# A change to a kernel

A Trainium2 kernel in raw Bass. Each change is traced through the code before it is run; then its result is given, and at the end why.

## The inputs

From the reference program:

~~~python
kernel_name = 'mk_conv_seq_d2_conv_nchw256_e588f0'
~~~

The reference program's inputs, by name, type and shape:

~~~text
x: float32 [8, 256, 128, 128]
L0_conv_pw1_w: float32 [256, 256]
L0_conv_pw1_b: float32 [256]
L0_conv_fc1_w: float32 [512, 256]
L0_conv_fc1_b: float32 [512]
L0_conv_fc2_w: float32 [256, 512]
L0_conv_fc2_b: float32 [256]
L0_conv_off_w: float32 [6, 256]
L0_conv_off_b: float32 [6]
L0_conv_dw3: float32 [256, 1, 3, 3]
L0_conv_dw5: float32 [256, 1, 5, 5]
L0_conv_dw7: float32 [256, 1, 7, 7]
L0_conv_pw_w: float32 [256, 768]
L0_conv_pw_b: float32 [256]
L1_conv_w_in: float32 [16, 256]
L1_conv_w_out: float32 [256, 16]
~~~

## The kernel

This version passes the check below. Parts that the changes do not touch are left out, as marked.

~~~python
from contextlib import ExitStack
import numpy as np
import concourse.bass as bass
from concourse import mybir
F32 = mybir.dt.float32
F16 = mybir.dt.float16
ALU = mybir.AluOpType
ACT = mybir.ActivationFunctionType
AX = mybir.AxisListType
P = 128
B, C = 8, 256
KH = C // P
PIX = P * P
ROWS = 4
CHUNK = ROWS * P
NCH = P // ROWS
XSLOTS = 4
PAD = 3
YP = P + 2 * PAD
TAP_ROWS = [(0, 3), (-1, 3), (1, 3), (-2, 2), (2, 2), (-3, 1), (3, 1)]
TSLOTS = sum(k for _, k in TAP_ROWS)
TCOLS = TSLOTS * P
PERIOD = 8
VCH = 4
BL = 32
HALF = NCH // 2
CR = 4
NV = P // VCH
HID = 2 * C
M = 16
NBINS = 180
OUT3 = 3 * P
OHU = 16
NOH = P // OHU
PW_SCALE = 64.0
PW1_SCALE = 8.0
SATURATED = 16.63553
XQ = 3 * NCH
FD, FA = 37, 3
OFFSETS, SHIFTS = 24, 31
LP, LA, LD = 30, 22, 73
def build(nc, t):
    with ExitStack() as ctx:
        def sb(name, shape, dt=F32):
            return ctx.enter_context(nc.sbuf_tensor(name, shape, dt))
        def sem(name):
            return ctx.enter_context(nc.semaphore(name))
# ... lines 48 to 51 left out
        for name in names:
            src = t[name]
            k[name] = sb("k_" + name, list(src.shape), F16 if name == "band" else F32)
        bias_hl = sb("bias_hl", [BL + 1, CHUNK], F16)
        w1h = sb("w1h", [P, KH, C], F16)
        w1l = sb("w1l", [P, KH, C], F16)
        ones16 = sb("ones16", [P, P], F16)
        ones = sb("ones", [P, P])
        wo16 = sb("wo16", [3 * M, C], F16)
        wol = sb("wol", [3 * M, C], F16)
        zeros16 = sb("zeros16", [1, NBINS], F16)
        arena = sb("arena", [P, 2 * P * YP], F16)
        hT = [arena[:, i * P * YP:(i + 1) * P * YP].rearrange("p (c y) -> p c y", y=YP) for i in range(2)]
        work2 = sb("work2", [P, 2 * 2 * TCOLS + 4 * OUT3 * 2], F16)
        gst0 = 4 * TCOLS
        gst = [work2[:, gst0 + 2 * OUT3 * s:gst0 + 2 * OUT3 * (s + 1)].bitcast(F32) for s in range(4)]
        MP = M * P
        f1 = work2[:, 0:4 * MP].bitcast(F32).rearrange("p (m c) -> p m c", m=M)
        mag_a = work2[:, 0:2 * MP].bitcast(F32)
        mag_b = work2[:, 2 * MP:4 * MP].bitcast(F32)
        gn = work2[:, 0:8 * P].bitcast(F32).rearrange("p (i u) -> p i u", i=4)
        bins = work2[0:1, 4 * MP:4 * MP + 14 * (NBINS + 2)].bitcast(F32).rearrange("p (i b) -> p i b", i=7)
        b1row = work2[0:BL + 1, 0:2 * CHUNK].bitcast(F32)
        b1h = work2[0:BL + 1, 2 * CHUNK:3 * CHUNK]
        woT = work2[0:3 * M, 3 * CHUNK:3 * CHUNK + 2 * C].bitcast(F32)
        G = ROWS * OUT3
        work3 = sb("work3", [P, 8 * G], F16)
# ... lines 79 to 85 left out
        EARLY = P - 16
        assert t3 >= 2 * G and CR == 4
        FC = 2 * KH * HID
# ... lines 89 to 93 left out
        def temp(*shape):
            size = int(np.prod(shape))
            a = work5[:, at[0]:at[0] + 2 * size].bitcast(F32)
            at[0] += 2 * size
            return a.rearrange("p (a b) -> p a b", a=shape[0]) if len(shape) == 2 else a
# ... lines 99 to 111 left out
        yst = [sb(f"yst{s}", [P, KH, CHUNK]) for s in range(2)]
# ... lines 113 to 131 left out
        R = sb("R", [P, TSLOTS])
# ... lines 133 to 144 left out
        ps = [ctx.enter_context(nc.psum_tensor(f"ps{i}", [P, 512], F32)) for i in range(8)]
        g_dram = nc.dram_tensor("conv_out", [P, P, OUT3], F32, kind="Internal").ap()
        y_dram = nc.dram_tensor("block_out", [KH, P, PIX], F32, kind="Internal").ap()
        e_dram = nc.dram_tensor("enhanced", [2 * M, P, P], F16, kind="Internal").ap()
# ... lines 149 to 159 left out
        t_ready = sem("t_ready")
        conv_ready, conv_out = sem("conv_ready"), sem("conv_out")
        g_out = [sem(f"g_out{s}") for s in range(4)]
        g_in = [sem(f"g_in{s}") for s in range(2)]
        g_early = sem("g_early")
        gh_done, glo_done = sem("gh_done"), sem("glo_done")
        xb_done, pw_ready = sem("xb_done"), sem("pw_ready")
        y_out = [sem(f"y_out{s}") for s in range(2)]
        xp_ready, xp_out = sem("xp_ready"), sem("xp_out")
        oh_in = [sem(f"oh_in{i}") for i in range(2)]
        ms_done, hist_done = sem("ms_done"), sem("hist_done")
        fcw_in = sem("fcw_in")
        sum_step = sem("sum_step")
        l_pe, l_act, l_dve = sem("l_pe"), sem("l_act"), sem("l_dve")
        e_out, e_in = sem("e_out"), [sem(f"e_in{i}") for i in range(2)]
        mix_ready, mix_out = sem("mix_ready"), sem("mix_out")
        passed = {e: sem("passed_" + e) for e in ("sp", "pool", "act", "dve", "pe")}
        SETUP = 17
        CX, C2, CV, CS = XSLOTS, 2, 2 * VCH, 6
        XI = 16 * XQ // XSLOTS
        XI1 = 16 * NCH // XSLOTS
        YI = 16 * NCH
        J4 = NCH // 4
        VS = 3 * NV
        SS = 1 + 2 * NCH
        block = ctx.enter_context(nc.Block())
        @block.sync
        def _(sp):
            for name in names:
                sp.dma_start(k[name][:], t[name]).then_inc(consts_in, 16)
            sp.dma_start(b1row, t["b1row"]).then_inc(consts_in, 16)
            sp.dma_start(woT, t["woT"]).then_inc(consts_in, 16)
            def load_x(n, phase, j, s):
                sp.wait_ge(x_used, n * XQ + j * 4 + (phase * NCH + 1 + s))
                src = x_in_d[bass.ds(n, 1), :, :, bass.ds((j * 4 + s) * CHUNK, CHUNK)].rearrange("n h p x -> p (n h) x")
                sp.dma_start(xr[s][:], src).then_inc(x_in[s], 16)
            def phase_a(n, onehots):
                sp.wait_ge(pw_ready, n * NCH + C2)
                sp.sem_inc(passed["sp"], 1)
                sp.dma_start(fc1T, t["fc1T"]).then_inc(fcw_in, 16)
                sp.dma_start(fc2T, t["fc2T"]).then_inc(fcw_in, 16)
                with sp.Fori(0, J4 // 4) as jj:
                    for i in range(8):
                        load_x(n, 0, jj * 2 + i // 4, i % 4)
                        if onehots and i % 2 == 0:
                            load_onehot(n, jj, i // 2)
                with sp.Fori(J4 // 4, J4 // 2) as jj:
                    for i in range(8):
                        load_x(n, 0, jj * 2 + i // 4, i % 4)
                sp.wait_ge(hb_ready, n * NCH + (NCH + CX))
                sp.wait_ge(x_used, n * XQ + (CX + NCH))
                sp.sem_inc(passed["sp"], 1)
            def load_onehot(n, jj, i):
                sp.wait_ge(hist_done, (n - 1) * NOH + jj * 4 + (i + 1))
                sp.sem_inc(passed["sp"], 1)
                sp.dma_start(onehot[i % 2], t["onehot"][:, bass.ds((jj * 4 + i) * OHU, OHU), :]).then_inc(oh_in[i % 2], 16)
            def load_enhanced(j, i):
                px = bass.ds((j * 4 + 2 * i) * CHUNK, 2 * CHUNK)
                sp.dma_start(enh_in[i][0:2 * M, :], e_flat[:, px]).then_inc(e_in[i], 16)
                sp.dma_start(enh_in[i][2 * M:3 * M, :], e_flat[0:M, px]).then_inc(e_in[i], 16)
            def load_y(n, j, s):
                sp.wait_ge(x_used, n * XQ + j * 4 + (NCH + 1 + s))
                sp.sem_inc(passed["sp"], 1)
                sp.dma_start(xr[s][:], y_dram[:, :, bass.ds((j * 4 + s) * CHUNK, CHUNK)].rearrange("h p x -> p h x"))\
                    .then_inc(x_in[s], 16)
            def store_out(n, j, s):
                sp.wait_ge(x_used, n * XQ + j * 4 + (NCH + CX + 1 + s))
                sp.sem_inc(passed["sp"], 1)
                sp.dma_start(out_d[bass.ds(n - 1, 1), :, :, bass.ds((j * 4 + s) * CHUNK, CHUNK)]
                             .rearrange("n h p x -> p (n h) x"), yst[s % 2][:]).then_inc(y_out[s % 2], 16)
            def start_mix(n):
                for i in range(2):
                    sp.wait_ge(y_out[i], (n - 1) * YI + (YI // 2 + 16))
                    sp.sem_inc(passed["sp"], 1)
                for s in range(4):
# ... lines 235 to 237 left out
                sp.sem_inc(passed["sp"], 1)
# ... lines 239 to 241 left out
                sp.sem_inc(passed["sp"], 1)
                for i in range(2):
                    load_enhanced(0, i)
            def mix_group(n, j, s, more):
                store_out(n, j, s)
                if more:
                    load_y(n, j + 1, s)
                    if s % 2:
                        sp.wait_ge(mix_ready, (n - 1) * NCH + j * 4 + (s + 1))
                        sp.sem_inc(passed["sp"], 1)
                        load_enhanced(j + 1, s // 2)
            def conv_group(n, j, g):
                for s in range(4):
                    sp.wait_ge(conv_out, n * P + j * 16 + (4 * g + s + 1 + CR))
                    sp.dma_start(g_dram[bass.ds(j * 16 + (4 * g + s), 1)].rearrange("c y f -> (c y) f"), gst[s])\
                        .then_inc(g_out[s], 16)
            def phase_c(n, mix):
                if mix:
                    start_mix(n)
                with sp.Fori(0, J4 - 1) as j:
                    for g in range(4):
                        conv_group(n, j, g)
                        if mix:
                            mix_group(n, j, g, True)
                for g in range(4):
                    conv_group(n, J4 - 1, g)
                    if mix:
                        mix_group(n, J4 - 1, g, False)
                    if g == 1:
                        for s in range(4):
                            sp.wait_ge(g_out[s], n * (16 * P // 4) + 16 * (EARLY // 4 + 1))
                            sp.sem_inc(passed["sp"], 1)
                        sp.dma_start(gl[0].rearrange("p (y f) -> p y f", y=ROWS)[0:EARLY], g_dram[0:EARLY, 0:ROWS, :])\
                            .then_inc(g_early, 16)
            def phase_d(n):
                for s in range(4):
                    sp.wait_ge(g_out[s], n * (16 * P // 4) + 16 * (P // 4 + 1))
                sp.wait_ge(x_used, n * XQ + (CX + 2 * NCH))
                sp.sem_inc(passed["sp"], 1)
                def load_d(j, s):
                    load_g(j, s)
                    load_x(n, 2, j, s)
                def load_g(j, s):
                    sp.wait_ge(glo_done, n * NCH + j * 4 + (s + 1))
                    sp.sem_inc(passed["sp"], 1)
                    sp.dma_start(gl[s % 2].rearrange("p (y f) -> p y f", y=ROWS),
                                 g_dram[:, bass.ds((j * 4 + s) * ROWS, ROWS), :]).then_inc(g_in[s % 2], 16)
                def store_y(j, s):
                    sp.wait_ge(x_used, n * XQ + j * 4 + (s + 1 + 2 * NCH + CX))
                    sp.sem_inc(passed["sp"], 1)
                    sp.dma_start(y_dram[:, :, bass.ds((j * 4 + s) * CHUNK, CHUNK)].rearrange("h p x -> p h x"),
                                 yst[s % 2][:]).then_inc(y_out[s % 2], 16)
                sp.dma_start(gl[0].rearrange("p (y f) -> p y f", y=ROWS)[EARLY:P], g_dram[EARLY:P, 0:ROWS, :])\
                    .then_inc(g_in[0], 16)
                load_g(0, 1)
                load_x(n, 2, 0, 0)
                load_x(n, 2, 0, 1)
                with sp.Fori(0, J4 - 1) as j:
                    for s in range(4):
                        load_d(j + (s + 2) // 4, (s + 2) % 4)
                        store_y(j, s)
                for s in range(4):
                    if s < 2:
                        load_d(J4 - 1, s + 2)
                    store_y(J4 - 1, s)
            e_flat = e_dram.rearrange("m y x -> m (y x)")
            phase_a(0, False)
            for s in range(XSLOTS):
                sp.sem_inc(x_in[s], XI1)
            phase_c(0, False)
            phase_d(0)
            with sp.Fori(1, B) as n:
                phase_a(n, True)
                phase_c(n, True)
                phase_d(n)
            with sp.Fori(0, NOH // 4) as jj:
                for i in range(4):
# ... lines 319 to 325 left out
            for g in range(4):
                mix_group(B, J4 - 1, g, False)
            for s in range(2):
                sp.wait_ge(y_out[s], 16 + B * YI)
        @block.gpsimd
        def _(pool):
            PL = nc.gpsimd
            pool.sem_inc(glo_done, C2)
            pool.sem_inc(v_step, CS)
            for h in range(2):
                PL.memset(hT[h][:, :, 0:PAD], 0.0).then_inc(setup, 1)
                PL.memset(hT[h][:, :, PAD + P:YP], 0.0).then_inc(setup, 1)
            def phase_a(n):
                pool.wait_ge(fc_pe, n * 5 + 1)
                pool.sem_inc(passed["pool"], 1)
                PL.memset(relu_lo[:, :], 0.0).then_inc(sum_step, 1)
                with pool.Fori(0, NCH) as c:
                    for h in range(2):
                        if h == 0:
                            pool.wait_ge(hi_done, n * NCH + (c + 1))
                        else:
                            pool.wait_ge(lo_done, n * NCH + (c + 1 + C2))
                        pool.sem_inc(passed["pool"], 1)
                        pool.wait_ge(sum_step, n * SS + c * 2 + (1 + h))
                        PL.tensor_tensor(relu_lo[:, :].rearrange("p (y c) -> p y c", y=ROWS),
                                         relu_lo[:, :].rearrange("p (y c) -> p y c", y=ROWS),
                                         hT[h][:, :, bass.ds(c * ROWS + PAD, ROWS)].rearrange("p c y -> p y c"), ALU.add)\
                            .then_inc(sum_step, 1)
            def load_taps(n, c, i):
                pool.wait_ge(v_step, n * VS + c * 6 + (3 * i + 1))
                pool.sem_inc(passed["pool"], 1)
                pool.dma_start(vbase[i][:], t["taps"][:, bass.ds((c * 2 + i) * VCH, VCH), :, :]).then_inc(v_in[i], 16)
            def split_taps(n, c, i, more=True):
                step = n * VS + c * 6 + 3 * i
                if more:
                    load_taps(n, c + i, 1 - i)
                pool.wait_ge(v_in[i], n * (16 * NV // 2) + c * 16 + 16)
                pool.wait_ge(v_step, step + CS)
                pool.sem_inc(passed["pool"], 1)
                PL.tensor_tensor(vsum[:], vbase[i][:], shifts[:].unsqueeze(1).to_broadcast([P, VCH, TSLOTS, PERIOD]),
                                 ALU.add).then_inc(v_step, 1)
                pool.wait_ge(t_ready, n * P + c * (2 * VCH) + (i * VCH + CV - VCH))
                pool.wait_ge(v_step, step + CS + 1)
                pool.sem_inc(passed["pool"], 1)
                PL.tensor_copy(vhl[i][0][:], vsum[:]).then_inc(v_step, 1)
                pool.wait_ge(v_step, step + CS + 2)
                PL.tensor_tensor(vhl[i][1][:], vsum[:], vhl[i][0][:], ALU.subtract).then_inc(v_step, 1)
            def add_block(n, j, s):
                pool.wait_ge(mix_out, (n - 1) * NCH + j * 4 + (s + 1 + C2))
                pool.wait_ge(x_in[s], n * XI + j * 16 + (XI1 + 16))
                PL.tensor_tensor(yst[s % 2][:], yst[s % 2][:], xr[s][:], ALU.add).then_inc(x_used, 1)
            def phase_c(n, mix):
                load_taps(n, 0, 0)
                pool.wait_ge(fc_dve, n * FD + SHIFTS)
                pool.sem_inc(passed["pool"], 1)
                split_taps(n, 0, 0)
                split_taps(n, 0, 1)
                with pool.Fori(0, J4 - 1) as j:
                    for i in range(2):
                        split_taps(n, j * 2 + (i + 1), 0)
                        split_taps(n, j * 2 + (i + 1), 1)
                        if mix:
                            add_block(n, j, 2 * i)
                            add_block(n, j, 2 * i + 1)
                split_taps(n, NV // 2 - 1, 0)
                split_taps(n, NV // 2 - 1, 1, more=False)
                if mix:
                    for s in range(4):
                        add_block(n, J4 - 1, s)
            def phase_d(n):
                with pool.Fori(0, J4) as j:
                    for s in range(4):
                        pool.wait_ge(gh_done, n * NCH + j * 4 + (s + 1))
                        PL.tensor_tensor(glo[s % 2], gl[s % 2], gh[s % 2], ALU.subtract).then_inc(glo_done, 1)
            phase_a(0)
            phase_c(0, False)
            phase_d(0)
            with pool.Fori(1, B) as n:
                phase_a(n)
                phase_c(n, True)
                phase_d(n)
            with pool.Fori(0, J4) as j:
                for s in range(4):
                    add_block(B, j, s)
        @block.scalar
        def _(act):
            S = nc.scalar
            for s in range(4):
                act.sem_inc(g_out[s], 16)
            for s in range(2):
                act.sem_inc(y_out[s], 16)
# ... lines 417 to 422 left out
            def flat(ap):
                return ap.rearrange("p m c -> p (m c)")
            def high_input(n, j, s):
                act.wait_ge(x_in[s], n * XI + j * 16 + 16)
                for h in range(KH):
                    ins = S.activation(xh[s % 2][:, h, :], xr[s][:, h, :], ACT.Identity,
                                       accum_out=xs[:, h, bass.ds(j * 4 + s, 1)])
                ins.then_inc(xh_done, 1)
            def relu_chunk(n, j, s):
                g = s % 2
# ... lines 433 to 440 left out
            def phase_a(n):
                with act.Fori(0, J4 - 1) as j:
                    for s in range(4):
                        relu_chunk(n, j, s)
                        high_input(n, j + (s + 2) // 4, (s + 2) % 4)
                for s in range(4):
                    relu_chunk(n, J4 - 1, s)
                    if s < 2:
                        high_input(n, J4 - 1, s + 2)
            def phase_b(n):
                act.wait_ge(fc_dve, n * FD + OFFSETS)
                S.activation(offt[:, :], off[:, :], ACT.Tanh).then_inc(fc_act, 1)
                act.wait_ge(fc_act, n * FA + 1)
                S.activation(th[:, 0:3], offt[:, 0:3], ACT.Tanh, scale=0.5).then_inc(fc_act, 1)
                S.activation(th[:, 3:6], offt[:, 3:6], ACT.Tanh).then_inc(fc_act, 1)
            def mix_group(n, j, g):
                act.wait_ge(mix_ready, (n - 1) * NCH + j * 4 + (g + 1))
                act.wait_ge(y_out[g % 2], (n - 1) * YI + j * 32 + (YI // 2 + 16 * (g // 2 + 1)))
                for h in range(KH):
                    ins = S.copy(yst[g % 2][:, h, :], ps[4 + 2 * (g % 2) + h][:, :])
                ins.then_inc(mix_out, 1)
            def phase_c(n, mix):
                with act.Fori(0, J4) as j:
                    for g in range(4):
                        for s in range(4):
                            act.wait_ge(conv_ready, n * P + j * 16 + (4 * g + s + 1 + CR))
                            act.wait_ge(g_out[s], n * (16 * P // 4) + j * 64 + 16 * (g + 1))
                            S.copy(gst[s], ps[s][:, 0:OUT3]).then_inc(conv_out, 1)
                        if mix:
                            mix_group(n, j, g)
            def phase_d(n):
                act.wait_ge(g_early, n * 16 + 16)
                act.sem_inc(passed["act"], 1)
                with act.Fori(0, J4) as j:
                    for s in range(4):
                        g = s % 2
                        act.wait_ge(g_in[g], n * (16 * NCH // 2) + j * 32 + 16 * (s // 2 + 1))
                        act.wait_ge(pw_ready, n * NCH + j * 4 + (s + 1))
                        S.copy(gh[g], gl[g]).then_inc(gh_done, 1)
                        act.wait_ge(x_in[s], n * XI + j * 16 + (2 * XI1 + 16))
                        for h in range(KH):
                            S.activation(xr[s][:, h, :], xr[s][:, h, :], ACT.Identity,
                                         bias=k["pwb"][:, h:h + 1]).then_inc(xb_done, 1)
            def phase_e1(n):
                for g in range(0, 8, 2):
                    act.wait_ge(l_pe, n * LP + (g + 1))
                    S.copy(flat(f1[:, 2 * g:2 * g + 2, :]), ps[g % 4][:, :]).then_inc(l_act, 1)
                for g in range(4):
                    act.wait_ge(l_pe, n * LP + (9 + 2 * g))
                    S.copy(flat(f2[:, 0, 4 * g:4 * g + 4, :]), ps[4 + g % 2][:, :]).then_inc(l_act, 1)
            def magnitudes(n):
                act.wait_ge(l_act, n * LA + 8)
                act.wait_ge(l_pe, n * LP + 16)
                S.activation(mag_a, flat(f2[:, 0, :, :]), ACT.Square).then_inc(l_act, 1)
                act.wait_ge(l_dve, n * LD + 10)
                S.activation(mag_b, mag_a, ACT.Sqrt).then_inc(l_act, 1)
            def columns_back(n, g):
                act.wait_ge(l_pe, n * LP + (19 + g))
                S.copy(flat(f1[:, 2 * g:2 * g + 2, :]), ps[g % 4][:, :]).then_inc(l_act, 1)
            def rows_back(n):
                for g in range(4):
                    act.wait_ge(l_pe, n * LP + (27 + g))
                    S.copy(flat(enh_hl[:, 0, 4 * g:4 * g + 4, :]), ps[4 + g % 3][:, :]).then_inc(l_act, 1)
            high_input(0, 0, 0)
            high_input(0, 0, 1)
            phase_a(0)
            phase_b(0)
            phase_c(0, False)
            phase_d(0)
            phase_e1(0)
            with act.Fori(1, B) as n:
                high_input(n, 0, 0)
                high_input(n, 0, 1)
                magnitudes(n - 1)
                phase_a(n)
                for g in range(5):
                    columns_back(n - 1, g)
                phase_b(n)
                for g in range(5, 8):
                    columns_back(n - 1, g)
                rows_back(n - 1)
                phase_c(n, True)
                phase_d(n)
                phase_e1(n)
            magnitudes(B - 1)
            for g in range(8):
                columns_back(B - 1, g)
# ... lines 528 to 532 left out
        def _(dve):
            V = nc.vector
# ... lines 535 to 543 left out
            dve.wait_ge(setup, SETUP - 7)
            V.tensor_scalar(b1h, b1row, PW1_SCALE, None, ALU.mult).then_inc(setup, 1)
            V.tensor_scalar(w1h[:, :, :], k["w1T"][:], PW1_SCALE, None, ALU.mult).then_inc(setup, 1)
            dve.wait_ge(setup, SETUP - 5)
            V.tensor_copy(bias_hl[0:1, :], b1h[0:1, :]).then_inc(setup, 1)
# ... lines 549 to 555 left out
            def flat(ap):
                return ap.rearrange("p m c -> p (m c)")
            def histogram_piece(n, jj, i):
                piece = magm[:, bass.ds((jj * 4 + i) * OHU, OHU)]
                dve.wait_ge(hist_done, n * NOH + jj * 4 + (i + 1))
                V.tensor_copy(ms[i % 2][:, :, 0], piece).then_inc(ms_done, 1)
                dve.wait_ge(ms_done, n * (2 * NOH) + jj * 8 + (2 * i + 1))
                V.tensor_tensor(ms[i % 2][:, :, 1], piece, ms[i % 2][:, :, 0], ALU.subtract).then_inc(ms_done, 1)
            def low_input(n, j, s):
                dve.wait_ge(xh_done, n * NCH + j * 4 + (s + 1))
                V.tensor_tensor(xl[s % 2], xr[s][:], xh[s % 2], ALU.subtract).then_inc(x_used, 1)
# ... lines 567 to 576 left out
            def phase_a(n, enhance):
                if not enhance:
                    with dve.Fori(0, J4 // 2 - 1) as jj:
                        for i in range(8):
                            chunk(n, jj, i)
                    for i in range(8):
                        chunk(n, J4 // 2 - 1, i, more=i < 6)
                    return
                with dve.Fori(0, NOH // 4) as jj:
                    for i in range(8):
                        if i % 2 == 0:
                            histogram_piece(n - 1, jj, i // 2)
                        chunk(n, jj, i)
                for c in range(NCH // 2, NCH):
                    chunk(n, c // 8, c % 8, more=c < NCH - 2)
                    if c == HALF:
                        histogram_out(n - 1)
                    if c == HALF + 2:
                        smooth(n - 1)
                    if c == HALF + 3:
                        find_peaks(n - 1)
                    if c == HALF + 4:
                        candidates(n - 1)
                    if c == HALF + 5:
                        take_largest(n - 1, 0)
                    if c == HALF + 6:
                        take_largest(n - 1, 1)
                    if c == HALF + 7:
                        single_peak(n - 1)
                    if c == HALF + 10:
                        near_peak(n - 1, 0)
                    if c == HALF + 11:
                        near_peak(n - 1, 1)
                    if c == HALF + 12:
                        gain_map(n - 1)
                    if c >= HALF + 12:
                        apply_gain(n - 1, c - HALF - 12)
            def phase_b(n):
                steps = [0]
                def step(ins):
                    steps[0] += 1
                    ins.then_inc(fc_dve, 1)
                def fc(ins):
                    step(ins)
                    dve.wait_ge(fc_dve, n * FD + steps[0])
                def fc_products(i):
                    dve.wait_ge(fc_pe, n * 5 + (i + 1))
# ... lines 624 to 633 left out
                assert steps[0] == 8, steps
                dve.wait_ge(ha_out, n * NCH + (NCH + C2))
                fc(V.tensor_reduce(g2[:, 1:2], relu_hi[:, :], AX.X, ALU.add))
                fc_products(3)
# ... lines 638 to 675 left out
            def phase_c(n):
                dve.sem_inc(passed["dve"], 1)
                with dve.Fori(0, NV // 2) as c:
                    for i in range(2):
                        dve.wait_ge(v_step, n * VS + c * 6 + (3 * i + CS + 3))
                        for ci in range(VCH):
                            u = ci % CR
                            dve.wait_ge(conv_ready, n * P + c * (2 * VCH) + (i * VCH + ci + 1))
                            for h in range(2):
                                ins = V.tensor_tensor(
                                    toep[u][h].rearrange("p (t a r) -> p t a r", t=TSLOTS, r=PERIOD),
                                    vhl[i][h][:, ci, :, :].unsqueeze(2).to_broadcast([P, TSLOTS, P // PERIOD, PERIOD]),
                                    k["band"][:].rearrange("p (a r) -> p a r", r=PERIOD).unsqueeze(1)
                                    .to_broadcast([P, TSLOTS, P // PERIOD, PERIOD]), ALU.mult)
                            ins.then_inc(t_ready, 1)
            def phase_d(n):
                def block_sum(j, s):
                    g = s % 2
                    dve.wait_ge(pw_ready, n * NCH + j * 4 + (s + 1 + C2))
                    dve.wait_ge(xb_done, n * (KH * NCH) + j * 8 + KH * (s + 1))
                    dve.wait_ge(y_out[g], n * YI + j * 32 + 16 * (s // 2 + 1))
                    dve.wait_ge(xp_ready, n * NCH + j * 4 + (s + 1))
                    for h in range(KH):
                        ins = V.scalar_tensor_tensor(out=yst[g][:, h, :], in0=ps[2 * g + h][:, :], scalar=1.0 / (PW1_SCALE * PW_SCALE),
                                                     in1=xr[s][:, h, :], op0=ALU.mult, op1=ALU.add)
                    ins.then_inc(x_used, 1)
                def project_out(j, s):
                    dve.wait_ge(xp_ready, n * NCH + j * 4 + (s + 1 + C2))
                    V.tensor_copy(xproj[:, :, bass.ds((j * 4 + s) * ROWS, ROWS)].rearrange("p m y -> p y m"),
                                  ps[4 + s % 2][:, 0:ROWS * M].rearrange("p (y m) -> p y m", y=ROWS)).then_inc(xp_out, 1)
                block_sum(0, 0)
                with dve.Fori(0, J4 - 1) as j:
                    for s in range(4):
                        block_sum(j + (s + 1) // 4, (s + 1) % 4)
                        project_out(j, s)
                for s in range(4):
                    if s < 3:
                        block_sum(J4 - 1, s + 1)
                    project_out(J4 - 1, s)
            done = [0]
            def st(n, ins):
                done[0] += 1
                ins.then_inc(l_dve, 1)
            def link(n, ins):
                st(n, ins)
                dve.wait_ge(l_dve, n * LD + done[0])
            def phase_e1(n):
                done[0] = 0
                for g in range(1, 8, 2):
                    dve.wait_ge(l_pe, n * LP + (g + 1))
                    st(n, V.tensor_copy(flat(f1[:, 2 * g:2 * g + 2, :]), ps[g % 4][:, :]))
                for g in range(4):
                    dve.wait_ge(l_pe, n * LP + (10 + 2 * g))
                    st(n, V.tensor_copy(flat(f2[:, 1, 4 * g:4 * g + 4, :]), ps[6 + g % 2][:, :]))
            def magnitudes(n):
                done[0] = 8
                dve.wait_ge(l_dve, n * LD + 8)
                dve.wait_ge(l_pe, n * LP + 16)
                link(n, V.tensor_tensor(mag_b, flat(f2[:, 1, :, :]), flat(f2[:, 1, :, :]), ALU.mult))
                dve.wait_ge(l_act, n * LA + 9)
                link(n, V.tensor_tensor(mag_a, mag_a, mag_b, ALU.add))
                dve.wait_ge(l_act, n * LA + 10)
                link(n, V.tensor_reduce(mag[:, :], mag_b.rearrange("p (m u) -> p u m", m=M), AX.X, ALU.add))
                link(n, V.tensor_tensor(magm[:, :], mag[:, :], k["high16"][:], ALU.mult))
                dve.sem_inc(passed["dve"], 1)
            N = NBINS
# ... lines 742 to 745 left out
            BIG = 1.0e30
            def histogram_out(n):
                done[0] = 12
                dve.wait_ge(hist_done, n * NOH + (NOH + C2))
                link(n, V.tensor_copy(h2[:, :], ps[4][0:2, 0:NBINS]))
            def smooth(n):
                dve.wait_ge(l_pe, n * LP + 17)
                link(n, V.tensor_copy(hp[:, 1:NBINS + 1], ps[5][0:1, 0:NBINS]))
                link(n, V.tensor_scalar(a_, hp[:, 0:N], 0.25, None, ALU.mult))
                link(n, V.scalar_tensor_tensor(out=b_, in0=hp[:, 1:N + 1], scalar=0.5, in1=a_, op0=ALU.mult, op1=ALU.add))
                link(n, V.scalar_tensor_tensor(out=es, in0=hp[:, 2:N + 2], scalar=0.25, in1=b_, op0=ALU.mult, op1=ALU.add))
                link(n, V.tensor_copy(e[:, 0:1], e[:, N:N + 1]))
                link(n, V.tensor_copy(e[:, N + 1:N + 2], e[:, 1:2]))
            def find_peaks(n):
                link(n, V.tensor_reduce(pc[:, 0:1], es, AX.X, ALU.add))
                link(n, V.tensor_scalar(pc[:, 1:2], pc[:, 0:1], 1.0 / N, None, ALU.mult))
                link(n, V.tensor_scalar(p1, es, pc[:, 1:2], None, ALU.is_gt))
                link(n, V.tensor_tensor(a_, es, e[:, 0:N], ALU.is_gt))
                link(n, V.tensor_tensor(b_, es, e[:, 2:N + 2], ALU.is_gt))
                link(n, V.tensor_tensor(p1, p1, a_, ALU.mult))
                link(n, V.tensor_tensor(p1, p1, b_, ALU.mult))
            def candidates(n):
                link(n, V.tensor_reduce(pc[:, 2:3], p1, AX.X, ALU.add))
                link(n, V.tensor_scalar(pc[:, 3:4], pc[:, 2:3], 0.5, None, ALU.is_lt))
                link(n, V.tensor_scalar(p1, p1, pc[:, 3:4], None, ALU.max))
                link(n, V.tensor_scalar(a_, p1, 1.0, BIG, ALU.subtract, ALU.mult))
                link(n, V.tensor_tensor(b_, p1, es, ALU.mult))
                link(n, V.tensor_tensor(msk, b_, a_, ALU.add))
# ... lines 774 to 783 left out
            def single_peak(n):
                link(n, V.tensor_scalar(pc[:, 10:11], pc[:, 2:3], 1.5, None, ALU.is_gt))
                link(n, V.tensor_scalar(pc[:, 11:12], pc[:, 10:11], -1.0, 1.0, ALU.mult, ALU.add))
                link(n, V.tensor_tensor(pc[:, 12:13], pc[:, 8:9], pc[:, 11:12], ALU.mult))
                link(n, V.scalar_tensor_tensor(out=pc[:, 9:10], in0=pc[:, 9:10], scalar=pc[:, 10:11], in1=pc[:, 12:13],
                                               op0=ALU.mult, op1=ALU.add))
                assert done[0] == 51, done
# ... lines 791 to 800 left out
            def gain_map(n):
                link(n, V.tensor_tensor(gn[:, 2, :], gn[:, 0, :], gn[:, 1, :], ALU.max))
                link(n, V.tensor_tensor(gn[:, 3, :], gn[:, 2, :], k["gain_d"][:], ALU.mult))
                link(n, V.tensor_tensor(gain[:, :], gn[:, 3, :], k["gain_lo"][:], ALU.add))
            def apply_gain(n, q):
                maps = f2[:, :, q * (M // 4):(q + 1) * (M // 4), :]
                st(n, V.tensor_tensor(maps, maps, gain[:, :].unsqueeze(1).unsqueeze(1).to_broadcast([P, 2, M // 4, P]),
                                      ALU.mult))
            def rows_back(n):
                assert done[0] == 69, done
                for g in range(4):
                    dve.wait_ge(l_act, n * LA + (19 + g))
                    st(n, V.tensor_tensor(flat(enh_hl[:, 1, 4 * g:4 * g + 4, :]), ps[4 + g % 3][:, :],
                                          flat(enh_hl[:, 0, 4 * g:4 * g + 4, :]), ALU.subtract))
                assert done[0] == LD, done
# ... lines 816 to 853 left out
        def _(pe):
            T = nc.tensor
# ... lines 856 to 862 left out
            def histogram_piece(n, jj, i):
                pe.wait_ge(ms_done, n * (2 * NOH) + jj * 8 + 2 * (i + 1))
                pe.wait_ge(oh_in[i % 2], n * (16 * NOH // 2) + jj * 32 + 16 * (i // 2 + 1))
                for u in range(OHU):
                    mm = T.matmul(ps[4][0:2, 0:NBINS], ms[i % 2][:, u, :], onehot[i % 2][:, u, :], start=False, stop=False,
                                  skip_group_check=True)
                mm.then_inc(hist_done, 1)
            def start_histogram():
                pe.sem_inc(passed["pe"], 1)
                T.matmul(ps[4][0:2, 0:NBINS], ones16[0:1, 0:2], zeros16[:, :], start=True, stop=False, skip_group_check=True)
            def chunk(n, jj, i):
# ... lines 874 to 882 left out
                for h in range(KH):
                    mm = T.matmul(ps[g][:, :], w1h[:, h, P:C], xl[g][:, h, :], start=False, stop=(h == KH - 1),
                                  skip_group_check=True)
                mm.then_inc(ha_ready, 1)
                pe.wait_ge(lo_done, n * NCH + jj * 8 + (i + 1))
                T.matmul(ps[2 + g][:, :], ones16[0:BL + 1, :], bias_hl[:, :], start=True, stop=False, skip_group_check=True)
                for r in range(ROWS):
                    for h in range(KH):
                        for part, w in ((xh, w1h), (xh, w1l), (xl, w1h)):
                            mm = T.matmul(ps[2 + g][:, r * P:(r + 1) * P], part[g][:, h, r * P:(r + 1) * P], w[:, h, 0:P],
                                          start=False, stop=(r == ROWS - 1 and h == KH - 1 and part is xl),
                                          skip_group_check=True)
                mm.then_inc(hb_ready, 1)
            def phase_a(n, enhance):
                if enhance:
                    for c in range(NCH):
                        chunk(n, c // 8, c % 8)
                        if c == 1:
                            pe.wait_ge(ms_done, (n - 1) * (2 * NOH) + 2)
                            start_histogram()
                        if c < HALF and c % 2:
                            histogram_piece(n - 1, c // 8, c % 8 // 2)
                        if c == HALF + 1:
                            histogram_sum(n - 1)
                        if c == HALF + 9:
                            spread_peaks(n - 1)
                else:
                    with pe.Fori(0, J4 // 2) as jj:
                        for i in range(8):
                            chunk(n, jj, i)
                pe.wait_ge(ha_out, n * NCH + (NCH + C2))
                pe.wait_ge(lo_done, n * NCH + (NCH + C2))
                pe.sem_inc(passed["pe"], 1)
            def relu_sums(n):
                pe.wait_ge(sum_step, n * SS + SS)
                pe.wait_ge(fc_dve, n * FD + 3)
                pe.sem_inc(passed["pe"], 1)
                for y in range(ROWS):
                    mm = T.matmul(ps[7][:, 6:7], relu_lo[:, y * P:(y + 1) * P], ones[:, 0:1], start=(y == 0), stop=(y == ROWS - 1))
                mm.then_inc(fc_pe, 1)
            def offset_products(n):
                pe.wait_ge(fc_dve, n * FD + 14)
                for h in range(KH):
                    mm = T.matmul(ps[7][:, 8:14], g2b[:, h, :], k["offT"][:, h, :], start=(h == 0), stop=(h == KH - 1))
                mm.then_inc(fc_pe, 1)
            def mean_products(n):
                pe.wait_ge(fc_dve, n * FD + 1)
                for o in range(KH):
                    for h in range(KH):
                        mm = T.matmul(ps[7][:, o:o + 1], k["w1T"][:, h, o * P:(o + 1) * P], xsum[:, h:h + 1],
                                      start=(h == 0), stop=(h == KH - 1))
                mm.then_inc(fc_pe, 1)
            def fc1_products(n):
                pe.wait_ge(fcw_in, n * 32 + 32)
                pe.wait_ge(fc_dve, n * FD + 2)
                for o in range(HID // P):
                    for h in range(KH):
                        mm = T.matmul(ps[7][:, KH + o:KH + o + 1], fc1T[:, h, o * P:(o + 1) * P], gap[:, h:h + 1],
                                      start=(h == 0), stop=(h == KH - 1))
                mm.then_inc(fc_pe, 1)
            def fc2_products(n):
                pe.wait_ge(fc_dve, n * FD + 10)
                for i in range(HID // P):
                    mm = T.matmul(ps[7][:, 2 * P:2 * P + C], hidb[:, i, :], fc2T[:, i, :], start=(i == 0), stop=(i == HID // P - 1))
                mm.then_inc(fc_pe, 1)
            def mix_group(n, j, g):
                i = g // 2
                pe.wait_ge(e_in[i], (n - 1) * (32 * J4) + j * 32 + 32)
                pe.wait_ge(mix_out, (n - 1) * NCH + j * 4 + (g + 1))
                for h in range(KH):
                    mm = T.matmul(ps[4 + 2 * (g % 2) + h][:, :], wol[:, h * P:(h + 1) * P],
                                  enh_in[i][:, (g % 2) * CHUNK:(g % 2 + 1) * CHUNK], start=True, stop=True)
                mm.then_inc(mix_ready, 1)
            def phase_c(n, mix):
                with pe.Fori(0, J4) as j:
                    for c in range(16):
                        u = c % CR
                        pe.wait_ge(t_ready, n * P + j * 16 + (c + 1 + CV))
                        pe.wait_ge(conv_out, n * P + j * 16 + (c + 1))
                        col = 0
                        for i, (dy, q) in enumerate(TAP_ROWS):
                            for hd, hw in ((0, 0), (0, 1), (1, 0)):
                                mm = T.matmul(ps[u][:, 0:q * P],
                                              hT[hd][:, bass.ds(j * 16 + c, 1), PAD + dy:PAD + dy + P].rearrange("p c y -> p (c y)"),
                                              toep[u][hw][:, col:col + q * P],
                                              start=(i == 0 and hd + hw == 0), stop=(i == len(TAP_ROWS) - 1 and hd == 1),
                                              skip_group_check=True)
                            col += q * P
                        mm.then_inc(conv_ready, 1)
                        if mix and c % 4 == 3:
                            mix_group(n, j, c // 4)
            def phase_d(n):
                def pointwise(j, s):
                    g = s % 2
                    pe.wait_ge(gh_done, n * NCH + j * 4 + (s + 1))
                    pe.wait_ge(x_used, n * XQ + j * 4 + (s + CX + 2 * NCH - 1))
                    parts = [a.rearrange("p (y q x) -> p q y x", y=ROWS, q=3) for a in (gh[g], glo[g])]
                    for i, (w, d) in enumerate(((pwh, 0), (pwl, 0), (pwh, 1))):
                        if d == 1:
                            pe.wait_ge(glo_done, n * NCH + j * 4 + (s + 1 + C2))
                            pe.sem_inc(passed["pe"], 1)
                        for h in range(KH):
                            for q in range(3):
                                mm = T.matmul(ps[2 * g + h][:, :], w[:, q, h * P:(h + 1) * P], parts[d][:, q, :, :],
                                              start=(i == 0 and q == 0), stop=(i == 2 and q == 2), skip_group_check=True)
                    mm.then_inc(pw_ready, 1)
                def project(j, s):
                    g = s % 2
                    pe.wait_ge(x_used, n * XQ + j * 4 + (s + 1 + CX + 2 * NCH))
                    pe.wait_ge(xp_out, n * NCH + j * 4 + (s + 1))
                    for r in range(ROWS):
                        for h in range(KH):
                            mm = T.matmul(ps[4 + g][:, r * M:(r + 1) * M], yst[g][:, h, r * P:(r + 1) * P], k["winT"][:, h, :],
                                          start=(h == 0), stop=(h == KH - 1))
                    mm.then_inc(xp_ready, 1)
                pe.wait_ge(fc_dve, n * FD + FD)
                pointwise(0, 0)
                with pe.Fori(0, J4 - 1) as j:
                    for s in range(4):
                        pointwise(j + (s + 1) // 4, (s + 1) % 4)
                        project(j, s)
                for s in range(4):
                    if s < 3:
                        pointwise(J4 - 1, s + 1)
                    project(J4 - 1, s)
            def phase_e1(n):
                pe.wait_ge(xp_out, n * NCH + (NCH + C2))
                for g in range(8):
                    if g >= 4:
                        pe.wait_ge(l_dve if g % 2 else l_act, n * (LD if g % 2 else LA) + ((g - 4) // 2 + 1))
                    for i in range(2):
                        mm = T.matmul(ps[g % 4][:, i * 2 * P:(i + 1) * 2 * P], xproj[:, 2 * g + i, :], k["dft_fwd"][:],
                                      start=True, stop=True)
                    mm.then_inc(l_pe, 1)
                pe.wait_ge(l_act, n * LA + 4)
                pe.wait_ge(l_dve, n * LD + 4)
                for g in range(4):
                    re, im = (f1[:, 4 * g:4 * g + 4, r * P:(r + 1) * P] for r in range(2))
                    if g >= 2:
                        pe.wait_ge(l_act, n * LA + (5 + g - 2))
                    T.matmul(ps[4 + g % 2][:, :], k["dft_c"][:], re, start=True, stop=False)
                    T.matmul(ps[4 + g % 2][:, :], k["dft_s"][:], im, start=False, stop=True).then_inc(l_pe, 1)
                    if g >= 2:
                        pe.wait_ge(l_dve, n * LD + (5 + g - 2))
                    T.matmul(ps[6 + g % 2][:, :], k["dft_c"][:], im, start=True, stop=False)
                    T.matmul(ps[6 + g % 2][:, :], k["dft_ns"][:], re, start=False, stop=True).then_inc(l_pe, 1)
            def histogram_sum(n):
                pe.wait_ge(l_dve, n * LD + 13)
                pe.sem_inc(passed["pe"], 1)
                T.matmul(ps[5][0:1, 0:NBINS], ones[0:2, 0:1], h2[:, :], start=True, stop=True).then_inc(l_pe, 1)
            def spread_peaks(n):
                pe.wait_ge(l_dve, n * LD + 51)
                pe.sem_inc(passed["pe"], 1)
                T.matmul(ps[6][:, 0:2], ones[0:1, :], pc[:, 8:10], start=True, stop=True).then_inc(l_pe, 1)
            def columns_back(n, g):
                pe.wait_ge(l_dve, n * LD + (66 + g // 2))
                pe.sem_inc(passed["pe"], 1)
                if g >= 4:
                    pe.wait_ge(l_act, n * LA + (11 + g - 4))
                for i in range(2):
                    m = 2 * g + i
                    T.matmul(ps[g % 4][:, i * 2 * P:(i + 1) * 2 * P], f2[:, 0, m, :], k["inv_cs"][:], start=True, stop=False)
                    mm = T.matmul(ps[g % 4][:, i * 2 * P:(i + 1) * 2 * P], f2[:, 1, m, :], k["inv_nsc"][:], start=False, stop=True)
                mm.then_inc(l_pe, 1)
            def rows_back(n):
                pe.wait_ge(l_act, n * LA + 18)
                for g in range(4):
                    if g == 3:
                        pe.wait_ge(l_dve, n * LD + 70)
                    for i in range(4):
                        m = 4 * g + i
                        T.matmul(ps[4 + g % 3][:, i * P:(i + 1) * P], f1[:, m, 0:P], k["inv_c"][:], start=True, stop=False)
                        mm = T.matmul(ps[4 + g % 3][:, i * P:(i + 1) * P], f1[:, m, P:2 * P], k["inv_ns"][:], start=False, stop=True)
                    mm.then_inc(l_pe, 1)
            phase_a(0, False)
            mean_products(0)
# ... lines 1059 to 1127 left out
def halves(a):
    return np.ascontiguousarray(np.swapaxes(a.reshape((-1, P) + a.shape[1:]), 0, 1))
# ... lines 1130 to 1140 left out
def kernel(**inputs):
# ... lines 1142 to 1147 left out
    arrays = {
        "x": a["x"].reshape(B, KH, P, PIX),
        "w1T": halves(a[L0 + "pw1_w"].T), "b1col": halves(a[L0 + "pw1_b"]),
        "b1row": np.tile(a[L0 + "pw1_b"][:P], (BL + 1, ROWS)),
        "fc1T": halves(a[L0 + "fc1_w"].T), "fc1b": halves(a[L0 + "fc1_b"]),
        "fc2T": halves(a[L0 + "fc2_w"].T), "fc2bB": np.tile(a[L0 + "fc2_b"][None], (P, 1)),
        "offT": halves(a[L0 + "off_w"][order].T), "offbB": np.tile(a[L0 + "off_b"][order][None], (P, 1)),
        "pwT": np.transpose(pw, (2, 1, 0)), "pwb": halves(a[L0 + "pw_b"]),
        "winT": halves(a["L1_conv_w_in"].T), "woT": np.tile(a["L1_conv_w_out"].T, (3, 1)),
# ... lines 1157 to 1161 left out
    t = {name: nc.dram_tensor("in_" + name, v.shape, mybir.dt.from_np(v.dtype), kind="ExternalInput").ap()
         for name, v in arrays.items()}
    t["out"] = nc.dram_tensor("out", (B, KH, P, PIX), F32, kind="ExternalOutput").ap()
# ... lines 1165 to 1168 left out
~~~

## The check

Each version is built for the chip and then run in the instruction-level simulator with its race detector on. The run must end, and the outputs must be finite and agree with the reference within bounds. A version can fail by a data race, a semaphore race, a deadlock, NaN or inf, wrong values, a read of memory that it has not written, or a refusal by the build. The simulator fills memory that was never written with NaN and refuses most reads of bytes that still belong to an earlier tile.

## Change 1, to the kernel above

~~~diff
--- before.py
+++ after.py
@@ -24,6 +24,7 @@
 VCH = 4
 BL = 32
 HALF = NCH // 2
+LATE = 3
 CR = 4
 NV = P // VCH
 HID = 2 * C
@@ -62,6 +63,8 @@
         zeros16 = sb("zeros16", [1, NBINS], F16)
         arena = sb("arena", [P, 2 * P * YP], F16)
         hT = [arena[:, i * P * YP:(i + 1) * P * YP].rearrange("p (c y) -> p c y", y=YP) for i in range(2)]
+        late = [arena[:, i * 2 * KH * CHUNK:(i + 1) * 2 * KH * CHUNK].bitcast(F32).rearrange("p (h x) -> p h x", h=KH)
+                for i in range(4 * LATE)]
         work2 = sb("work2", [P, 2 * 2 * TCOLS + 4 * OUT3 * 2], F16)
         gst0 = 4 * TCOLS
         gst = [work2[:, gst0 + 2 * OUT3 * s:gst0 + 2 * OUT3 * (s + 1)].bitcast(F32) for s in range(4)]
@@ -169,6 +172,7 @@
         oh_in = [sem(f"oh_in{i}") for i in range(2)]
         ms_done, hist_done = sem("ms_done"), sem("hist_done")
         fcw_in = sem("fcw_in")
+        pads = sem("pads")
         sum_step = sem("sum_step")
         l_pe, l_act, l_dve = sem("l_pe"), sem("l_act"), sem("l_dve")
         e_out, e_in = sem("e_out"), [sem(f"e_in{i}") for i in range(2)]
@@ -182,6 +186,8 @@
         J4 = NCH // 4
         VS = 3 * NV
         SS = 1 + 2 * NCH
+        def staged(j, s):
+            return late[4 * (j - (J4 - LATE)) + s] if isinstance(j, int) and j >= J4 - LATE else yst[s % 2]
         block = ctx.enter_context(nc.Block())
         @block.sync
         def _(sp):
@@ -290,20 +296,20 @@
                     sp.wait_ge(x_used, n * XQ + j * 4 + (s + 1 + 2 * NCH + CX))
                     sp.sem_inc(passed["sp"], 1)
                     sp.dma_start(y_dram[:, :, bass.ds((j * 4 + s) * CHUNK, CHUNK)].rearrange("h p x -> p h x"),
-                                 yst[s % 2][:]).then_inc(y_out[s % 2], 16)
+                                 staged(j, s)[:]).then_inc(y_out[s % 2], 16)
                 sp.dma_start(gl[0].rearrange("p (y f) -> p y f", y=ROWS)[EARLY:P], g_dram[EARLY:P, 0:ROWS, :])\
                     .then_inc(g_in[0], 16)
                 load_g(0, 1)
                 load_x(n, 2, 0, 0)
                 load_x(n, 2, 0, 1)
-                with sp.Fori(0, J4 - 1) as j:
+                with sp.Fori(0, J4 - LATE) as j:
                     for s in range(4):
                         load_d(j + (s + 2) // 4, (s + 2) % 4)
                         store_y(j, s)
-                for s in range(4):
-                    if s < 2:
-                        load_d(J4 - 1, s + 2)
-                    store_y(J4 - 1, s)
+                for c in range(NCH - 4 * LATE + 2, NCH):
+                    load_d(c // 4, c % 4)
+                for c in range(NCH - 4 * LATE, NCH):
+                    store_y(c // 4, c % 4)
             e_flat = e_dram.rearrange("m y x -> m (y x)")
             phase_a(0, False)
             for s in range(XSLOTS):
@@ -335,6 +341,13 @@
             for h in range(2):
                 PL.memset(hT[h][:, :, 0:PAD], 0.0).then_inc(setup, 1)
                 PL.memset(hT[h][:, :, PAD + P:YP], 0.0).then_inc(setup, 1)
+            def clear_pads(n):
+                for i in range(2):
+                    pool.wait_ge(y_out[i], (n - 1) * YI + (YI // 2 + 16))
+                pool.sem_inc(passed["pool"], 1)
+                for h in range(2):
+                    PL.memset(hT[h][:, :, 0:PAD], 0.0).then_inc(pads, 1)
+                    PL.memset(hT[h][:, :, PAD + P:YP], 0.0).then_inc(pads, 1)
             def phase_a(n):
                 pool.wait_ge(fc_pe, n * 5 + 1)
                 pool.sem_inc(passed["pool"], 1)
@@ -401,6 +414,7 @@
             phase_c(0, False)
             phase_d(0)
             with pool.Fori(1, B) as n:
+                clear_pads(n)
                 phase_a(n)
                 phase_c(n, True)
                 phase_d(n)
@@ -512,6 +526,9 @@
                 high_input(n, 0, 0)
                 high_input(n, 0, 1)
                 magnitudes(n - 1)
+                for i in range(2):
+                    act.wait_ge(y_out[i], (n - 1) * YI + (YI // 2 + 16))
+                act.sem_inc(passed["act"], 1)
                 phase_a(n)
                 for g in range(5):
                     columns_back(n - 1, g)
@@ -693,10 +710,11 @@
                     g = s % 2
                     dve.wait_ge(pw_ready, n * NCH + j * 4 + (s + 1 + C2))
                     dve.wait_ge(xb_done, n * (KH * NCH) + j * 8 + KH * (s + 1))
-                    dve.wait_ge(y_out[g], n * YI + j * 32 + 16 * (s // 2 + 1))
+                    if staged(j, s) is yst[g]:
+                        dve.wait_ge(y_out[g], n * YI + j * 32 + 16 * (s // 2 + 1))
                     dve.wait_ge(xp_ready, n * NCH + j * 4 + (s + 1))
                     for h in range(KH):
-                        ins = V.scalar_tensor_tensor(out=yst[g][:, h, :], in0=ps[2 * g + h][:, :], scalar=1.0 / (PW1_SCALE * PW_SCALE),
+                        ins = V.scalar_tensor_tensor(out=staged(j, s)[:, h, :], in0=ps[2 * g + h][:, :], scalar=1.0 / (PW1_SCALE * PW_SCALE),
                                                      in1=xr[s][:, h, :], op0=ALU.mult, op1=ALU.add)
                     ins.then_inc(x_used, 1)
                 def project_out(j, s):
@@ -704,14 +722,14 @@
                     V.tensor_copy(xproj[:, :, bass.ds((j * 4 + s) * ROWS, ROWS)].rearrange("p m y -> p y m"),
                                   ps[4 + s % 2][:, 0:ROWS * M].rearrange("p (y m) -> p y m", y=ROWS)).then_inc(xp_out, 1)
                 block_sum(0, 0)
-                with dve.Fori(0, J4 - 1) as j:
+                with dve.Fori(0, J4 - LATE - 1) as j:
                     for s in range(4):
                         block_sum(j + (s + 1) // 4, (s + 1) % 4)
                         project_out(j, s)
-                for s in range(4):
-                    if s < 3:
-                        block_sum(J4 - 1, s + 1)
-                    project_out(J4 - 1, s)
+                for c in range(NCH - 4 * LATE - 4, NCH):
+                    if c < NCH - 1:
+                        block_sum((c + 1) // 4, (c + 1) % 4)
+                    project_out(c // 4, c % 4)
             done = [0]
             def st(n, ins):
                 done[0] += 1
@@ -992,19 +1010,19 @@
                     pe.wait_ge(xp_out, n * NCH + j * 4 + (s + 1))
                     for r in range(ROWS):
                         for h in range(KH):
-                            mm = T.matmul(ps[4 + g][:, r * M:(r + 1) * M], yst[g][:, h, r * P:(r + 1) * P], k["winT"][:, h, :],
+                            mm = T.matmul(ps[4 + g][:, r * M:(r + 1) * M], staged(j, s)[:, h, r * P:(r + 1) * P], k["winT"][:, h, :],
                                           start=(h == 0), stop=(h == KH - 1))
                     mm.then_inc(xp_ready, 1)
                 pe.wait_ge(fc_dve, n * FD + FD)
                 pointwise(0, 0)
-                with pe.Fori(0, J4 - 1) as j:
+                with pe.Fori(0, J4 - LATE - 1) as j:
                     for s in range(4):
                         pointwise(j + (s + 1) // 4, (s + 1) % 4)
                         project(j, s)
-                for s in range(4):
-                    if s < 3:
-                        pointwise(J4 - 1, s + 1)
-                    project(J4 - 1, s)
+                for c in range(NCH - 4 * LATE - 4, NCH):
+                    if c < NCH - 1:
+                        pointwise((c + 1) // 4, (c + 1) % 4)
+                    project(c // 4, c % 4)
             def phase_e1(n):
                 pe.wait_ge(xp_out, n * NCH + (NCH + C2))
                 for g in range(8):
~~~

### Trace

**Step 1, the diff in order.**
- `LATE = 3`, `late`: twelve F32 views [128, 2, 512] laid over `arena`, the storage of `hT[0]` and `hT[1]`.
- `pads`: a new semaphore.
- `staged(j, s)`: gives `late[4*(j-5)+s]` for a Python int j >= 5, otherwise `yst[s % 2]`.
- SP phase_d: stores read `staged`; the loop runs 5 trips, then loads 22..31, then stores 20..31.
- Pool: `clear_pads(n)` at the head of each n >= 1, waiting on `y_out`, with four memsets on `hT`.
- ACT: two `y_out` waits after `magnitudes(n - 1)`.
- DVE `block_sum`: writes `staged`, with the `y_out` wait only for `yst`; loop 4 trips, then a static tail.
- PE `project`: reads `staged`; loop 4 trips, then a static tail.

**Step 2, do the views fit?** `arena` has 2*128*134 = 34304 F16 elements. Each late view takes 2*2*512 = 2048, and twelve take 24576. `hT[0]` ends at 17152, so late[0..7] lie in `hT[0]`, late[8] straddles the border, and late[9..11] lie in `hT[1]`. In bounds, with 4-byte aligned starts; no SBUF growth. VectorE output, TensorE stationary read and DMA source in SBUF are all legal.

**Step 3, loop coverage.** DVE: `block_sum(0,0)`, then trips j=0..3 give sums 1..16 and outputs 0..15. The tail c=16..31 gives sums 17..31 and outputs 16..31. PE has the same split for pointwise and project. Chunks 17..19 have int j=4, so `yst`; chunk 20 has j=5, so late[0]; chunk 31 has late[11]. Inside the Fori loops the index is not an int, so `yst`, and the largest chunk there is 16. SP loop j=0..4: loads 2..21, stores 0..19; then loads 22..31 and stores 20..31. All three engines agree on each chunk's buffer.

**Step 4, does loading ahead of the stores deadlock?** Load 31 waits for x_used at n*96+96, which the preset of 4 turns into sum 27 done. Sum 27 waits for `pw_ready`, `xb_done` and `xp_ready`, and no longer for `y_out`. Sums 18 and 19 need stores 16 and 17, both issued inside the SP loop. No late sum needs a store. No cycle appears.

**Step 5, many stores in flight on one `y_out`.** Stores 20, 22, ..., 30 can now overlap on `y_out[0]`. The Trainium skill says in its DMA page that two DMAs in flight on one semaphore make an intermediate value ambiguous. Which waits see such values? Sum 18 waits for n*512+160 = preset 16 plus nine stores (0..16), before store 18 can exist. The next waits are at (n-1)*512+272 = 16 + 16*16, the full total of phase D. Output stores follow `start_mix`, whose printed wait is that same total. No partial value is relied on.

**Step 6, do late writes collide with readers of `hT`?** `block_sum` waits for `pw_ready`, and PE issues pointwise after its convolution matmuls, which complete in order. Pool's sums over `hT` reach PE through `sum_step` at n*SS+SS in `relu_sums`. These are ordered before late[0] is written. Left-out lines 79 to 111 might carry other views of `arena`; nothing printed shows one.

**Step 7, the next image's ACT writes to `hT`.** ACT runs `magnitudes(n - 1)` first, which waits for l_pe at (n-1)*LP+16. PE reaches that in `phase_e1`, after every project. Then the `y_out` total covers the store reads. So ACT follows both kinds of reader of the late buffers. `relu_chunk` and `chunk` are partly left out, so DVE's write of the low half cannot be read here; it needs the high part from ACT.

**Step 8, the pad memsets against the same readers.** `clear_pads(n)` follows Pool's `phase_d(n-1)`. Its only waits are:

`pool.wait_ge(y_out[i], (n - 1) * YI + (YI // 2 + 16))`

That proves the sixteen stores of each parity landed. Does it prove that PE finished reading the late buffers? Store 31 waits for x_used with sum 31 done. Sum 31 waits for `xp_ready` at n*32+32; with the preset of C2=2 that is thirty real increments, projects 0..29. It also waits for `pw_ready` of pointwise 31, and PE's tail issues at c=30 `pointwise(31)`, `project(30)`, then at c=31 `project(31)`. So projects 30 and 31 come after everything that chain carries.

Does Pool learn of them another way? Its last phase_d wait is `gh_done` for chunk 31, which precedes pointwise 31. The next PE-derived wait, `fc_pe` at n*5+1, stands in `phase_a(n)`, after the memsets. `project(31)` waits for x_used of sum 31 and `xp_out`, and store 31 waits for the same sum, so they run side by side. The former wait of Pool on anything from `project` does not exist.

**Step 9, do the bytes really overlap?** late[11] is elements 22528..24575. `hT[1]` column 41 begins at 17152+41*134 = 22646, so its front pad is 22646..22648, inside late[11]. `project(31)` reads `staged(j, s)[:, h, r * P:(r + 1) * P]` for both h and all four r, which is the whole view. Column 30 has its pad at 21172..21174, inside late[10], read by `project(30)`. Pool writes both by `PL.memset(hT[h][:, :, 0:PAD], 0.0)`. It is a write against a PE read of the same partitions with no ordering edge, first for n=1.

**Step 10, pads against the convolution.** Nothing waits for `pads`. The convolution is reached through later Pool work (`sum_step`, `v_step`), and each Q7 core takes instructions in turn, so the last completion implies the memsets. Interior writes by ACT beside the memsets touch different bytes.

**Step 11, weighing.** Bounds, chunk mapping, deadlock and the shared `y_out` come out clean. The missing order between Pool's memset of the `hT[1]` pads and PE's projects 30 and 31 exists in every schedule as an absent edge. In time, the store's completion latency often hides it, so values might stay right, but a detector that works by ordering should report it at the start of image 1. The forecast is a data race.

Verdict before the run: it fails with a data race (chance of passing: 15 in 100).

### Result

The version failed with a data race.

~~~text
RaceCondition: Single-core race (core 0)
WRITE(arena) without proper synchronization with prior op READ(arena) which is PE instruction #4519, but this WRITE is only synchronized with PE instructions through #4518.
Prior Instruction I-8607 :  PE Matmult wait:S[xp_out]>=31 out=[dt.float32@ps4_set:[[512, 128], [1, 16]]] in=[dt.float32@k_winT_set:[[32, 128], [1, 16]], dt.float32@arena_set+10240:[[17152, 128], [1, 128]]] start_tensor_calc=True stop_tensor_calc=False tile_size=(128, 128) tile_position=(0, 0) 
Current Instruction I-2302 :  PL Memset out=[dt.float16@arena_set+17152:[[34304, 128], [134, 128], [1, 3]]] mode=Const constant=0  update:S[pads]++1
~~~

## Trying a fix

Steps 8 and 9 found it: READ #4519 waits for `xp_out` 31 and reads `arena_set+10240` in F32, which is late[10], so it is `project(30)`. The WRITE at F16 +17152 is `clear_pads(1)` on `hT[1]`. Pool needs the full `xp_ready` count, which also covers `project(31)`.

~~~diff
--- before.py
+++ after.py
@@ -343,4 +343,5 @@
                 PL.memset(hT[h][:, :, PAD + P:YP], 0.0).then_inc(setup, 1)
             def clear_pads(n):
+                pool.wait_ge(xp_ready, (n - 1) * NCH + (NCH + C2))
                 for i in range(2):
                     pool.wait_ge(y_out[i], (n - 1) * YI + (YI // 2 + 16))
~~~

The new wait is the one `project_out` uses for chunk 31, 34 at n=1, so both last projects precede the memsets. No project needs the waiting Pool, so no cycle appears. The next `xp_ready` increments follow Pool's `glo_done` in phase_d(n), so no semaphore race should arise. What remains is a hidden fault: `pads` is unwaited, and the left-out part of `chunk` decides how DVE's low writes are ordered. Both look covered by existing waits. Chance of passing: 87 in 100.

The patched version passed the check.

The run confirms that the `xp_ready` wait removes the reported race and that no second fault shows in the simulator; the patched version was not run on a chip. It cures the fault and keeps the whole change, giving up only the overlap of the memsets with projects 30 and 31. A Pool wait on `xp_out` at the same count could serve too. The forecast's "Both look covered" rests partly on left-out lines.

## Why change 1 failed

The rule is the message's: a write needs an order after the prior read. The Trainium skill's architecture page agrees that engines run in parallel and that unsynchronised access is a real hazard. Before the change `project` read `yst`, and the pads were cleared once, at setup, so no memset could meet its reads. A chip could corrupt the projection (not run).

The trace in hindsight. The forecast of a data race was right, and by the true cause. Steps 8 and 9 decided it, and both hold. The named matmul meets the pad of `hT[1]` column 25, at 17152 + 25*134 = 20502, in the same view as the column 30 that step 9 used. The result settles the absent edge for chunk 30. Chunk 31 lacks it by the same code, but the message does not name it; the patched version orders both. Its pass also settles the doubts about left-out lines in steps 6 and 7, for the simulator only. That store latency often hides the race was a guess.

To carry over. When a buffer is laid over storage that another engine later clears, list every reader of the new views, and check that the clearing engine's waits cover the last read by each of them. A wait for the store's completion does not cover a matmul that reads the same buffer beside it.
